# Zero padding of the last down-projection weight chunk, and completion tracking of the output stores per residual-row buffer

A Trainium2 kernel in raw Bass, reviewed for correctness before it was run.

## The reference

~~~python
import numpy as np
import jax
import jax.numpy as jnp
def _softmax(x, axis=-1):
    return jax.nn.softmax(x, axis=axis)
def _gelu(x):
    return jax.nn.gelu(x, approximate=True)
def _silu(x):
    return jax.nn.silu(x)
def _sigmoid(x):
    return jax.nn.sigmoid(x)
def _layernorm(x, axis=-1, eps=1e-05):
    m = jnp.mean(x, axis=axis, keepdims=True)
    v = jnp.var(x, axis=axis, keepdims=True)
    return (x - m) / jnp.sqrt(v + eps)
def _scatter_add(tgt, idx, src, axis=0):
    return tgt.at[idx].add(src)
def _segment_sum(src, seg, n):
    return jax.ops.segment_sum(src, seg, n)
kernel_name = 'mk_adaln_d1_jaxref_r4_08cac4'
def setup_inputs(seed: int=0):
    np.random.seed(seed)
    _w = jnp.asarray
    def _L0_attn_setup():
        import jax, jax.numpy as jnp
        import numpy as np
        ROPE_DIM = 64
        GN_GROUPS = 32
        GN_CHANNELS = 512
        GN_EPS = 1e-05
        def rope_rotate(x):
            T = x.shape[-2]
            inv_freq = 1.0 / 10000.0 ** (jnp.arange(0, ROPE_DIM, 2, dtype=jnp.float32) / ROPE_DIM)
            freqs = jnp.arange(T, dtype=jnp.float32)[:, None] * inv_freq[None, :]
            freqs = jnp.repeat(freqs, 2, axis=-1)
            cos, sin = (jnp.cos(freqs), jnp.sin(freqs))
            xr = x[..., :ROPE_DIM]
            x1, x2 = (xr[..., 0::2], xr[..., 1::2])
            rot = jnp.stack((-x2, x1), axis=-1).reshape(xr.shape)
            xr = xr * cos + rot * sin
            return jnp.concatenate([xr, x[..., ROPE_DIM:]], axis=-1)
        def group_norm_rows(x2d, weight, bias):
            N, Cc = x2d.shape
            xg = x2d.reshape(N, GN_GROUPS, Cc // GN_GROUPS)
            mu = xg.mean(-1, keepdims=True)
            var = xg.var(-1, keepdims=True)
            xn = ((xg - mu) * jax.lax.rsqrt(var + GN_EPS)).reshape(N, Cc)
            return xn * weight + bias
        def _reference_tuple_inner(X, S_n, W_Q, hh_b, gn_weight, gn_bias):
            B, T, _ = X.shape
            Q = jax.nn.relu(rope_rotate(X @ W_Q))
            H = jnp.tanh(Q + hh_b)
            C = H.shape[-1]
            out = group_norm_rows(H.reshape(-1, C), gn_weight, gn_bias).reshape(B, T, C)
            out = jnp.swapaxes(out, -2, -1).reshape(B, T, C)
            return (out, S_n)
        key = jax.random.key(seed)
        ks = jax.random.split(key, 4)
        B, T, I, C = (2, 1024, 512, 512)
        X = jax.random.normal(ks[0], (B, T, I), dtype=jnp.float32)
        S_n = jnp.zeros((B, C), dtype=jnp.float32)
        W_Q = jax.random.normal(ks[1], (I, C), dtype=jnp.float32) / I
        hh_b = jax.random.normal(ks[2], (C,), dtype=jnp.float32) * 0.02
        gn_weight = jnp.ones((C,), dtype=jnp.float32)
        gn_bias = jnp.zeros((C,), dtype=jnp.float32)
        return {'X': X, 'S_n': S_n, 'W_Q': W_Q, 'hh_b': hh_b, 'gn_weight': gn_weight, 'gn_bias': gn_bias}
    _L0_attn_in = _L0_attn_setup()
    def _L0_ffn_setup():
        import jax, jax.numpy as jnp
        import numpy as np
        HIDDEN = 512
        INTER = 1376
        LUT_SIZE = 16
        def _ghost_linear(x, idx, lut):
            w = lut[idx]
            return jnp.einsum('bsh,oh->bso', x, w)
        key = jax.random.key(seed)
        k_x, k_lut, k_g, k_u, k_d = jax.random.split(key, 5)
        x = jax.random.normal(k_x, (2, 1024, HIDDEN), dtype=jnp.float32)
        lut = jax.random.normal(k_lut, (LUT_SIZE,), dtype=jnp.float32) * 0.02
        gate_idx = jax.random.randint(k_g, (INTER, HIDDEN), 0, LUT_SIZE, dtype=jnp.int32)
        up_idx = jax.random.randint(k_u, (INTER, HIDDEN), 0, LUT_SIZE, dtype=jnp.int32)
        down_idx = jax.random.randint(k_d, (HIDDEN, INTER), 0, LUT_SIZE, dtype=jnp.int32)
        return {'x': x, 'lut': lut, 'gate_idx': gate_idx, 'up_idx': up_idx, 'down_idx': down_idx}
    _L0_ffn_in = _L0_ffn_setup()
    _L0_c = _w((lambda *s: np.random.randn(*s).astype(np.float32) * 0.05)(2, 512))
    _L0_wmod = _w((lambda *s: np.random.randn(*s).astype(np.float32) * 0.05)(512, 6 * 512) * 512 ** (-0.5))
    _d = {'L0_attn_X': _L0_attn_in['X'], 'L0_attn_S_n': _L0_attn_in['S_n'], 'L0_attn_W_Q': _L0_attn_in['W_Q'], 'L0_attn_hh_b': _L0_attn_in['hh_b'], 'L0_attn_gn_weight': _L0_attn_in['gn_weight'], 'L0_attn_gn_bias': _L0_attn_in['gn_bias'], 'L0_ffn_lut': _L0_ffn_in['lut'], 'L0_ffn_gate_idx': _L0_ffn_in['gate_idx'], 'L0_ffn_up_idx': _L0_ffn_in['up_idx'], 'L0_ffn_down_idx': _L0_ffn_in['down_idx'], 'L0_c': _L0_c, 'L0_wmod': _L0_wmod}
    _x0 = _d['L0_attn_X']
    _d['L0_attn_X'] = jax.random.normal(jax.random.fold_in(jax.random.key(seed), 1), (2, 2048, 512), dtype=_x0.dtype)
    del _x0
    return _d
def reference(L0_attn_X, L0_attn_S_n, L0_attn_W_Q, L0_attn_hh_b, L0_attn_gn_weight, L0_attn_gn_bias, L0_ffn_lut, L0_ffn_gate_idx, L0_ffn_up_idx, L0_ffn_down_idx, L0_c, L0_wmod):
    def _L0_attn_ref(X, S_n, W_Q, hh_b, gn_weight, gn_bias):
        import jax, jax.numpy as jnp
        import numpy as np
        ROPE_DIM = 64
        GN_GROUPS = 32
        GN_CHANNELS = 512
        GN_EPS = 1e-05
        def rope_rotate(x):
            T = x.shape[-2]
            inv_freq = 1.0 / 10000.0 ** (jnp.arange(0, ROPE_DIM, 2, dtype=jnp.float32) / ROPE_DIM)
            freqs = jnp.arange(T, dtype=jnp.float32)[:, None] * inv_freq[None, :]
            freqs = jnp.repeat(freqs, 2, axis=-1)
            cos, sin = (jnp.cos(freqs), jnp.sin(freqs))
            xr = x[..., :ROPE_DIM]
            x1, x2 = (xr[..., 0::2], xr[..., 1::2])
            rot = jnp.stack((-x2, x1), axis=-1).reshape(xr.shape)
            xr = xr * cos + rot * sin
            return jnp.concatenate([xr, x[..., ROPE_DIM:]], axis=-1)
        def group_norm_rows(x2d, weight, bias):
            N, Cc = x2d.shape
            xg = x2d.reshape(N, GN_GROUPS, Cc // GN_GROUPS)
            mu = xg.mean(-1, keepdims=True)
            var = xg.var(-1, keepdims=True)
            xn = ((xg - mu) * jax.lax.rsqrt(var + GN_EPS)).reshape(N, Cc)
            return xn * weight + bias
        def _reference_tuple_inner(X, S_n, W_Q, hh_b, gn_weight, gn_bias):
            B, T, _ = X.shape
            Q = jax.nn.relu(rope_rotate(X @ W_Q))
            H = jnp.tanh(Q + hh_b)
            C = H.shape[-1]
            out = group_norm_rows(H.reshape(-1, C), gn_weight, gn_bias).reshape(B, T, C)
            out = jnp.swapaxes(out, -2, -1).reshape(B, T, C)
            return (out, S_n)
        return _reference_tuple_inner(X, S_n, W_Q, hh_b, gn_weight, gn_bias)[0]
    def _L0_ffn_ref(x, lut, gate_idx, up_idx, down_idx):
        import jax, jax.numpy as jnp
        import numpy as np
        HIDDEN = 512
        INTER = 1376
        LUT_SIZE = 16
        def _ghost_linear(x, idx, lut):
            w = lut[idx]
            return jnp.einsum('bsh,oh->bso', x, w)
        gate = _ghost_linear(x, gate_idx, lut)
        up = _ghost_linear(x, up_idx, lut)
        h = jax.nn.silu(gate) * up
        return _ghost_linear(h, down_idx, lut)
    x = L0_attn_X
    mod = (_silu(L0_c) @ L0_wmod).reshape(L0_c.shape[0], 6, 1, -1)
    sa, ca, ga, sb, cb, gb = (mod[:, 0], mod[:, 1], mod[:, 2], mod[:, 3], mod[:, 4], mod[:, 5])
    ga = (2 * (ga >= 0) - 1) * jnp.maximum(jnp.abs(ga), 0.25)
    gb = (2 * (gb >= 0) - 1) * jnp.maximum(jnp.abs(gb), 0.25)
    h = _layernorm(x, axis=-1) * (1 + ca) + sa
    x = x + ga * _L0_attn_ref(h, L0_attn_S_n, L0_attn_W_Q, L0_attn_hh_b, L0_attn_gn_weight, L0_attn_gn_bias)
    h = _layernorm(x, axis=-1) * (1 + cb) + sb
    x = x + gb * _L0_ffn_ref(h, L0_ffn_lut, L0_ffn_gate_idx, L0_ffn_up_idx, L0_ffn_down_idx)
    return x
_drawn_inputs = setup_inputs
def setup_inputs(seed=0):
    import zlib
    import numpy as np
    out = dict(_drawn_inputs(seed))
    spreads = {'L0_attn_S_n': (0.0, 0.1),
     'L0_attn_gn_weight': (1.0, 0.2),
     'L0_attn_gn_bias': (0.0, 0.341)}
    factors = {}
    for name, (base, spread) in spreads.items():
        noise = np.random.default_rng([zlib.crc32(name.encode()), seed]).standard_normal(out[name].shape)
        drawn = base * np.exp(spread * noise) if base else spread * noise
        out[name] = jnp.asarray(drawn.astype(out[name].dtype))
    for name, factor in factors.items():
        out[name] = (out[name] * factor).astype(out[name].dtype)
    return out
~~~

## The kernel before

This version failed with a data race:

~~~text
RaceCondition: Single-core race (core 0)
WRITE(w_all) without proper synchronization with prior op WRITE(w_all) which is DVE instruction #984, but this WRITE is only synchronized with DVE instructions through #983.
Prior Instruction I-3037 : DVE TensorScalarPtr wait:S[dstep]>=335 out=[dt.float16@w_all_set+16384:[[33792, 128], [1, 512]]] in=[dt.float32@work_set:[[4096, 128], [1, 512]], 1] op0=AluOpType.mult reverse0=False op1=AluOpType.bypass reverse1=False apply_transpose=False is_tensor_scalar_addr=False is_scalar_tensor_tensor=False is_tensor_tensor_scan=False negate_second_output=False  update:S[w_hi]++1
Current Instruction I-3038 : DVE Memset out=[dt.uint32@w_all_set+1630208:[[16896, 32], [1, 256]]] mode=Const constant=0 
~~~

Parts that the change does not touch are left out, as marked.

~~~python
from contextlib import ExitStack, contextmanager
import numpy as np
import concourse.bass as bass
from concourse import mybir
F32 = mybir.dt.float32
F16 = mybir.dt.float16
I32 = mybir.dt.int32
ALU = mybir.AluOpType
ACT = mybir.ActivationFunctionType
AX = mybir.AxisListType.X
RMAX = bass.bass_isa.ReduceOp.max
P = 128
BATCH, T, C = 2, 2048, 512
BLK = 512
A = BLK // P
K = C // P
NB = T // BLK
F = 1376
J = -(-F // P)
F_LAST = F - (J - 1) * P
GRP, GSZ = 32, 16
ROPE = 64
S = 2
G = BATCH * NB // S
LUT = 16
EPS = 1e-5
RSQRT_SEED = float(0x5F3759DF)
EXP1 = float(1 << 23)
SA, CA, GA, SB, CB, GB = range(6)
NCH = 3 * J
AHEAD = 4
SPLIT = ((0, 0), (0, 1), (1, 0))
class Steps:
    def __init__(self, eng, sem):
        self.eng, self.sem, self.base, self.n = eng, sem, 0, 0
    def step(self, ins):
        ins.then_inc(self.sem, 1)
        self.n += 1
        self.eng.wait_ge(self.sem, self.base + self.n)
    @contextmanager
    def loop(self, first, end, per):
# ... lines 42 to 46 left out
        self.base, self.n = start + (end - first) * per, 0
def reach(eng, sem, value):
    if not isinstance(value, int) or value > 0:
        eng.wait_ge(sem, value)
def build(nc, x, wq, hh_b, gn_w, gn_b, lut, idx, c_t, wmod, cos, sin, out):
    x2_dram = nc.dram_tensor("x2_dram", (BATCH, NB, P, A * C), F32, kind="Internal").ap()
# ... lines 53 to 56 left out
    with ExitStack() as ctx:
        def sb(name, shape, dt):
            return ctx.enter_context(nc.sbuf_tensor(name, shape, dt))
        def sem(name):
            return ctx.enter_context(nc.semaphore(name))
        w_all = sb("w_all", [P, 2 * 3 * J * BLK], F16)
        W = [w_all[:, h * 3 * J * BLK:(h + 1) * 3 * J * BLK] for h in range(2)]
        MOD_AT = (0, 8, 16, 24, NCH + 16, NCH + 24)
        mod_w = [w_all[:, at * BLK:at * BLK + 2 * K * C].bitcast(F32).rearrange("p (k n) -> p k n", k=K)
                 for at in MOD_AT]
        hid = [sb(f"hid{h}", [P, J * S * BLK], F16) for h in range(2)]
        h2 = [sb(f"h2_{h}", [P, S, K, BLK], F16) for h in range(2)]
        work = sb("work", [P, 2 * A * C], F32)
        H = work[:, 0:A * C].rearrange("p (a n) -> p a n", a=A)
        hq_all = work[:, A * C:2 * A * C].bitcast(F16)
        hq = [hq_all[:, h * K * BLK:(h + 1) * K * BLK].rearrange("p (k n) -> p k n", k=K) for h in range(2)]
        R = [sb(f"R{i}", [P, A * C], F32) for i in range(2)]
        xa = sb("xa", [P, A, C], F32)
        h32 = sb("h32", [P, 2, BLK], F32)
        sq = sb("sq", [P, 2, BLK], F32)
        WQ = [sb(f"WQ{h}", [P, K, C], F16) for h in range(2)]
        cosT = sb("cosT", [P, T // P * (ROPE // 2)], F32)
        sinT = sb("sinT", [P, T // P * (ROPE // 2)], F32)
        hhS = sb("hhS", [P, C], F32)
        gaB = sb("gaB", [P, BATCH, C], F32)
        gbB = sb("gbB", [P, BATCH, C], F32)
        sg = sb("sg", [P, S, BLK], F32)
        ident = sb("ident", [P, P], F32)
        vec = sb("vec", [P, 5, K, BATCH], F32)
        gnw = sb("gnw", [P, K], F32)
        gnb = sb("gnb", [P, K], F32)
        cT = sb("cT", [P, K, BATCH], F32)
        lutS = sb("lutS", [P, LUT], F32)
        lutD = sb("lutD", [P, LUT // 2], F32)
        st = sb("st", [P, A, 6], F32)
        mv = sb("mv", [P, A, 2], F32)
        ls = sb("ls", [P, 5, A], F32)
        gs = sb("gs", [P, 4, A * GRP], F32)
        col = sb("col", [P, 16], F32)
        hd = sb("hd", [P, S, BLK], F32)
        ps = ctx.enter_context(nc.psum_tensor("ps", [P, 8 * BLK], F32))
        def bank(i):
            return ps[:, i * BLK:(i + 1) * BLK]
        GU, TB, QY = (0, 1, 2, 3), (4, 5), (6, 7)
        h2_flat = [h.rearrange("p s k n -> p (s k n)").bitcast(F32) for h in h2]
        def part(t, i):
            return t[:, i * BLK:(i + 1) * BLK]
        class Scratch:
            def __init__(self, idx, bit, mask, pairs):
                self.idx, self.bit = [i.bitcast(I32) for i in idx], [b.bitcast(I32) for b in bit]
                self.mask, self.pairs = [m.bitcast(I32) for m in mask], pairs
        in_attn = Scratch([part(h2_flat[0], i) for i in (0, 1)], [part(h2_flat[0], i) for i in (2, 3)],
                          [part(h2_flat[1], i) for i in (0, 1, 2)],
                          [[part(hid[i][:, :].bitcast(F32), g) for g in range(8)] for i in range(2)])
        in_ffn = Scratch([h32[:, i] for i in range(2)], [sq[:, i] for i in range(2)], [xa[:, i] for i in range(3)],
                         [[part(work, g) for g in range(8)], [part(R[g // 4], g % 4) for g in range(8)]])
        def scratch(early):
            return in_attn if early else in_ffn
        (c_wqmax, c_wqall, c_sq, c_isq, c_s, c_is, c_sh, c_kappa, c_kappa2, c_e, c_tmp) = \
            (col[:, i:i + 1] for i in range(11))
        x_in = sem("x_in"); x_in_h = sem("x_in_h"); rows_in = [sem("rows_in0"), sem("rows_in1")]
        wq_in = sem("wq_in"); const_in = sem("const_in"); rope_in = sem("rope_in")
        mod_in = [sem(f"mod_in{s}") for s in range(6)]
        idx_in = [sem("idx_in0"), sem("idx_in1")]
        x2_out = sem("x2_out"); y_out = sem("y_out")
        id_zero = sem("id_zero"); id_ready = sem("id_ready"); wq_all = sem("wq_all")
        dstep = sem("dstep")
        silu_c = sem("silu_c"); vec_mm = sem("vec_mm"); row_mm = sem("row_mm")
        vec_ready = sem("vec_ready"); row_ready = sem("row_ready")
        wq_max = sem("wq_max"); wq_ready = sem("wq_ready"); scales_ready = sem("scales_ready")
        ln_stats = sem("ln_stats"); xn_ready = sem("xn_ready"); xt_ready = sem("xt_ready")
        h32_ready = sem("h32_ready"); hi_ready = sem("hi_ready"); lo_ready = sem("lo_ready")
        q_ready = sem("q_ready"); q_taken = sem("q_taken"); pre_tanh = sem("pre_tanh"); tanh_ready = sem("tanh_ready")
        centered = sem("centered"); squared = sem("squared"); sq_summed = sem("sq_summed")
        g_ready = sem("g_ready"); gt_ready = sem("gt_ready"); x2_ready = sem("x2_ready")
        idx_used = sem("idx_used"); bit_ready = sem("bit_ready"); w_hi = sem("w_hi"); pairs_ready = sem("pairs_ready"); w_built = sem("w_built")
        gu_ready = sem("gu_ready"); silu_ready = sem("silu_ready"); hd_ready = sem("hd_ready")
        hid_hi_ready = sem("hid_hi_ready"); hid_ready = sem("hid_ready")
        y_ready = sem("y_ready"); o_ready = sem("o_ready")
        block = ctx.enter_context(nc.Block())
        LN_A = [0, 1, 2, 3, 8, 9, 10, 11]
        LN_B = [4, 5, 6, 7, 12, 13, 14, 15]
        R_A = [0, 1, 2, 3, 6, 7, 8, 9]
        R_D = [4, 5, 10, 11, 12, 13, 14, 15]
        @block.sync
        def _(sp):
            def load_x(src, m, tile=xa):
                reach(sp, xt_ready, K * m if tile is xa else 0)
                sp.dma_start(tile[:], src).then_inc(x_in if tile is xa else x_in_h, 16)
            def load_idx(w, par, early):
                reach(sp, idx_used, w - 1)
                sp.dma_start(scratch(early).idx[par], idx[w] if isinstance(w, int) else
                             idx[bass.ds(w, 1)].squeeze(0)).then_inc(idx_in[par], 16)
            def load_rows(r, src):
                sp.dma_start(R[r].rearrange("p (q n) -> p q n", q=A), src).then_inc(rows_in[r], 16)
            def rows_of_block(b, q):
                return x.rearrange("b (m p q) n -> b q p m n", p=P, q=A)[b, q]
            def x2_of_block(b, q):
                return x2_dram.rearrange("b m p (q n) -> b q p m n", q=A)[b, q]
            sp.dma_start(cT[:], c_t).then_inc(const_in, 16)
            sp.dma_start(lutS[:], lut.partition_broadcast(P)).then_inc(const_in, 16)
            sp.dma_start(hhS[:], hh_b.partition_broadcast(P)).then_inc(const_in, 16)
            sp.dma_start(gnw[:], gn_w).then_inc(const_in, 16)
            sp.dma_start(gnb[:], gn_b).then_inc(const_in, 16)
            load_x(x_toks[0, 0], 0)
            wq_f32 = hid[0][:, 0:2 * K * C].bitcast(F32).rearrange("p (k n) -> p k n", k=K)
            sp.dma_start(wq_f32, wq.rearrange("(k p) n -> p k n", p=P)).then_inc(wq_in, 16)
            mod_v = wmod.rearrange("(k p) (s n) -> s p k n", p=P, s=6)
            for s in (SA, CA, GA):
                sp.dma_start(mod_w[s], mod_v[s]).then_inc(mod_in[s], 16)
            sp.dma_start(cosT[:], cos).then_inc(rope_in, 16)
            sp.dma_start(sinT[:], sin).then_inc(rope_in, 16)
            load_rows(0, rows_of_block(0, 0))
            for s in (SB, CB, GB):
                sp.dma_start(mod_w[s], mod_v[s]).then_inc(mod_in[s], 16)
            load_idx(0, 0, True)
            load_idx(1, 1, True)
            for q in range(NB):
                if q + 1 < NB:
                    load_x(x_toks[0, q + 1], q + 1)
                    reach(sp, x2_out, 16 * q)
                    load_rows((q + 1) % 2, rows_of_block(0, q + 1))
                for i in range(2, AHEAD + 2):
                    if i == AHEAD + 1:
                        sp.wait_ge(x2_ready, K * (q + 1))
                        sp.dma_start(x2_of_block(0, q), R[q % 2].rearrange("p (q n) -> p q n", q=A)) \
                          .then_inc(x2_out, 16)
                    w = AHEAD * q + i
                    if w < AHEAD * NB:
                        load_idx(w, w % 2, True)
            sp.wait_ge(x2_out, 16 * NB)
            load_x(x2_rows[0, 0], LN_B[0])
            load_x(x2_rows[0, 1], LN_B[1], H)
            sp.wait_ge(lo_ready, K * (LN_B[1] + 1))
            for w in (AHEAD * NB, AHEAD * NB + 1):
                load_idx(w, w % 2, False)
            with sp.Fori(AHEAD * NB // 2 + 1, NCH // 2) as i:
                for par in range(2):
                    load_idx(2 * i + par, par, False)
            load_idx(NCH - 1, 0, False)
            def load_ffn_block(blk):
                load_x(x2_rows[blk // NB, blk % NB], LN_B[blk])
            def out_rows_of(g, s, first):
                blk = g * S + s
                with sp.Fori(first, first + A // 2) as q:
                    sp.wait_ge(o_ready, blk * A + q + 1)
                    sp.dma_start(out_rows[blk // NB, blk % NB, :, bass.ds(q, 1), :].squeeze(1),
                                 R[R_D[blk] % 2][:, bass.ds(q * C, C)]).then_inc(y_out, 16)
            def down_io(g):
                for s in range(S):
                    out_rows_of(g, s, 0)
                    if g + 1 < G and s == 0:
                        load_ffn_block((g + 1) * S + 1)
                    if g == 0 and s == 1:
                        load_x(x_toks[1, 0], LN_A[NB])
                    if g == 1 and s == 1:
                        load_ffn_block(3 * S)
                    out_rows_of(g, s, A // 2)
            def load_down_rows(g, s):
                blk = g * S + s
                if g >= 2:
                    sp.wait_ge(y_out, 16 * A * (blk - 1))
                load_rows(R_D[blk] % 2, x2_rows[blk // NB, blk % NB])
            for g in range(G):
                if g == 0:
                    sp.wait_ge(w_built, NCH)
                    load_ffn_block(S)
                if g == 1:
                    for q in range(NB):
                        n = NB + q
                        if q == 0:
                            sp.wait_ge(y_out, 16 * A * (S - 1))
                            load_rows(R_A[n] % 2, rows_of_block(1, 0))
                        if q + 1 < NB:
                            load_x(x_toks[1, q + 1], LN_A[n] + 1)
                            if q == 0:
                                sp.wait_ge(y_out, 16 * A * S)
                            reach(sp, x2_out, 16 * n)
                            load_rows(R_A[n + 1] % 2, rows_of_block(1, q + 1))
                        sp.wait_ge(x2_ready, K * (n + 1))
                        sp.dma_start(x2_of_block(1, q), R[R_A[n] % 2].rearrange("p (q n) -> p q n", q=A)) \
                          .then_inc(x2_out, 16)
                    sp.wait_ge(x2_out, 16 * BATCH * NB)
                    load_ffn_block(2 * S)
                for s in range(S):
                    load_down_rows(g, s)
                down_io(g)
            sp.wait_ge(y_out, 16 * A * BATCH * NB)
        @block.gpsimd
        def _(pool):
            nc.gpsimd.memset(ident[:], 0.0).then_inc(id_zero, 1)
            pool.wait_ge(id_zero, 1)
            nc.gpsimd.affine_select(out=ident[:], in_=ident[:], compare_op=ALU.not_equal, fill=1.0, base=0,
                                    pattern=[[-1, P]], channel_multiplier=1).then_inc(id_ready, 1)
            pool.wait_ge(wq_max, 1)
            nc.gpsimd.partition_all_reduce(c_wqall, c_wqmax, P, RMAX).then_inc(wq_all, 1)
            def split_lo(m, hi, lo):
                for k in range(K):
                    pool.wait_ge(hi_ready, K * m + k + 1)
                    nc.gpsimd.tensor_tensor(lo[:, k], h32[:, k % 2], hi[:, k], ALU.subtract).then_inc(lo_ready, 1)
            def table_lo(w, par, early):
                pool.wait_ge(w_hi, w + 1)
                hi, lo = (W[h][:, bass.ds(w * BLK, BLK)] for h in range(2))
                nc.gpsimd.tensor_tensor(lo, scratch(early).pairs[par][0], hi, ALU.subtract).then_inc(w_built, 1)
            split_lo(0, hq[0], hq[1])
            with pool.Fori(0, NB - 1) as q:
                table_lo(AHEAD * q, 0, True)
                split_lo(q + 1, hq[0], hq[1])
                for i in range(1, AHEAD):
                    table_lo(AHEAD * q + i, i % 2, True)
            for w in range(AHEAD * (NB - 1), AHEAD * NB):
                table_lo(w, w % 2, True)
            for s in range(S):
                split_lo(LN_B[s], h2[0][:, s], h2[1][:, s])
            with pool.Fori(AHEAD * NB // 2, NCH // 2) as i:
                for par in range(2):
                    table_lo(2 * i + par, par, False)
            table_lo(NCH - 1, 0, False)
            for g in range(G):
                if g == 1:
                    split_lo(LN_A[NB], hq[0], hq[1])
                    with pool.Fori(LN_A[NB] + 1, LN_A[2 * NB - 1] + 1) as m:
                        split_lo(m, hq[0], hq[1])
                if g + 1 < G:
                    for s in range(S):
                        split_lo(LN_B[(g + 1) * S + s], h2[0][:, s], h2[1][:, s])
        @block.scalar
        def _(act):
            def norm(m, x_=xa):
                act.wait_ge(ln_stats, m + 1)
                for a in range(A):
                    ins = nc.scalar.activation(x_[:, a], x_[:, a], ACT.Identity,
                                               bias=ls[:, 3, a:a + 1], scale=ls[:, 2, a:a + 1])
                ins.then_inc(xn_ready, 1)
            def affine(m, scale, shift, b, dest, dest_free):
                for k in range(K):
                    act.wait_ge(xt_ready, K * m + k + 1)
                    reach(act, lo_ready, K * m + max(k - 1, 0))
                    nc.scalar.activation(h32[:, k % 2], bank(TB[k % 2]), ACT.Identity,
                                         bias=vec[:, shift, k, b:b + 1], scale=vec[:, scale, k, b:b + 1]) \
                      .then_inc(h32_ready, 1)
                    act.wait_ge(h32_ready, K * m + k + 1)
# ... lines 299 to 313 left out
            def hid_hi(g, j, s):
                u = (g * J + j) * S + s
                act.wait_ge(hd_ready, u + 1)
                nc.scalar.activation(hid[0][:, bass.ds((j * S + s) * BLK, BLK)], hd[:, s], ACT.Copy) \
                  .then_inc(hid_hi_ready, 1)
            def pair_tables(w, par, early):
                act.wait_ge(bit_ready, w + 1)
                reach(act, w_built, w - 1)
                s_ = scratch(early)
                for g in range(8):
# ... lines 324 to 347 left out
            act.wait_ge(vec_ready, 2)
            act.wait_ge(w_built, AHEAD * NB)
            for s in range(S):
                norm(LN_B[s], H if s else xa)
# ... lines 352 to 359 left out
            tables_units(0)
            with act.Fori(1, (NCH - 1 - first) // 2) as j:
                tables_units(j)
            with act.Fori((NCH - 1 - first) // 2, J) as j:
                for s in range(S):
                    silu(0, j, s)
# ... lines 366 to 371 left out
            for g in range(G):
# ... lines 373 to 395 left out
                if g + 1 < G:
                    for s in range(S):
                        blk = (g + 1) * S + s
                        norm(LN_B[blk])
                        affine(LN_B[blk], CB, SB, blk // NB, h2[0][:, s], lambda: None)
        @block.vector
        def _(dve):
            steps = Steps(dve, dstep)
            step = steps.step
            v = nc.vector
# ... lines 406 to 414 left out
            def stats(m, x_=xa):
                if x_ is xa:
                    late = not isinstance(m, int) or m > LN_B[1]
                    dve.wait_ge(x_in, 16 * m + (0 if late else 16))
                else:
                    dve.wait_ge(x_in_h, 16)
                for a in range(A):
                    ins = v.bn_stats(st[:, a], x_[:, a])
# ... lines 423 to 426 left out
                step(ins)
                reach(dve, xn_ready, m)
                step(v.tensor_scalar(ls[:, 0], mv[:, :, 1], EPS, None, ALU.add))
                rsqrt(ls[:, 0], ls[:, 1], ls[:, 2])
                v.scalar_tensor_tensor(ls[:, 3], mv[:, :, 0], -1.0, ls[:, 2], ALU.mult, ALU.mult) \
                 .then_inc(ln_stats, 1)
            def rope_relu(n, q, a):
                reach(dve, pre_tanh, A * n + a)
                dve.wait_ge(q_ready, A * n + a + 1)
                Q = bank(QY[a % 2])
                half = ROPE // 2
                at = (q * A + a) * half
                cs, sn = cosT[:, bass.ds(at, half)], sinT[:, bass.ds(at, half)]
                Qr = Q[:, 0:ROPE].rearrange("p (i e) -> p e i", e=2)
                rot2 = gs2[:, 0:ROPE].rearrange("p (i e) -> p e i", e=2)
# ... lines 442 to 452 left out
            def center(n, a):
                dve.wait_ge(tanh_ready, A * n + a + 1)
                Hg = H[:, a].rearrange("p (g e) -> p g e", e=GSZ)
                sums = gs[:, 0, a * GRP:(a + 1) * GRP]
# ... lines 457 to 460 left out
            def sum_squares(n, a):
                dve.wait_ge(squared, A * n + a + 1)
                v.tensor_reduce(gs[:, 1, a * GRP:(a + 1) * GRP], sq[:, a % 2].rearrange("p (g e) -> p g e", e=GSZ),
                                axis=AX, op=ALU.add).then_inc(sq_summed, 1)
            def group_scale(n, b):
                dve.wait_ge(sq_summed, A * n + A)
                step(v.tensor_scalar(gs[:, 1], gs[:, 1], 1.0 / GSZ, EPS, ALU.mult, ALU.add))
                rsqrt(gs[:, 1], gs[:, 2], gs[:, 3])
# ... lines 469 to 474 left out
            def rows_ready(n, b, r, loads):
                dve.wait_ge(rows_in[r], 16 * loads)
                for k in range(K):
                    Rk = R[r][:, k * C:(k + 1) * C]
                    ins = v.scalar_tensor_tensor(Rk, gaB[:, b], gnb[:, k:k + 1], Rk, ALU.mult, ALU.add)
                step(ins)
            def residual(n, r):
                for k in range(K):
                    Rk = R[r][:, k * C:(k + 1) * C]
                    dve.wait_ge(gt_ready, K * n + k + 1)
                    v.scalar_tensor_tensor(Rk, bank(TB[k % 2]), gnw[:, k:k + 1], Rk, ALU.mult, ALU.add) \
                     .then_inc(x2_ready, 1)
# ... lines 487 to 490 left out
            def low_bit(w, par, early):
                dve.wait_ge(idx_in[par], 16 * ((w - par) // 2 + 1) if isinstance(w, int) else 8 * (w - par) + 16)
                s_ = scratch(early)
                v.tensor_scalar(s_.bit[par], s_.idx[par], 1, None, ALU.bitwise_and).then_inc(bit_ready, 1)
            def build_chunk(w, par, early, more=True):
# ... lines 496 to 499 left out
                if more:
                    low_bit(w + 1, 1 - par, early)
                dve.wait_ge(idx_used, w + 1)
                dve.wait_ge(pairs_ready, w + 1)
                g = s_.pairs[par]
                for level, span in ((0, 1), (1, 2), (2, 4)):
# ... lines 506 to 508 left out
                    step(ins)
                v.tensor_scalar(W[0][:, bass.ds(w * BLK, BLK)], g[0], 1.0, None, ALU.mult).then_inc(w_hi, 1)
            def hidden(g, j, s):
                u = (g * J + j) * S + s
                reach(dve, hid_ready, u - 1)
                dve.wait_ge(silu_ready, u + 1)
                v.scalar_tensor_tensor(hd[:, s], bank(GU[2 * s + 1]), c_kappa, sg[:, s], ALU.mult, ALU.mult) \
                 .then_inc(hd_ready, 1)
            def hid_lo(g, j, s):
                u = (g * J + j) * S + s
                dve.wait_ge(hid_hi_ready, u + 1)
                at = bass.ds((j * S + s) * BLK, BLK)
                v.tensor_tensor(hid[1][:, at], hd[:, s], hid[0][:, at], ALU.subtract).then_inc(hid_ready, 1)
            def down_out(g, s, q, b, par):
                d = (g * S + s) * A + q
                r = R_D[g * S + s] % 2
                dve.wait_ge(y_ready, d + 1)
                step(v.scalar_tensor_tensor(hd[:, par], bank(QY[par]), c_kappa2, gbB[:, b], ALU.mult, ALU.mult))
                Rq = R[r][:, bass.ds(q * C, C)]
                v.tensor_tensor(Rq, hd[:, par], Rq, ALU.add).then_inc(o_ready, 1)
            dve.wait_ge(const_in, 80)
            gs2 = gs[:, 2]
            def magnitude(dst, src):
# ... lines 532 to 553 left out
            wq_s = hid[1][:, 0:2 * K * C].bitcast(F32)
            dve.wait_ge(wq_in, 16)
            magnitude(wq_s, wq_f32)
            v.tensor_reduce(c_wqmax, wq_s, axis=AX, op=ALU.max).then_inc(wq_max, 1)
            stats(0)
            dve.wait_ge(wq_all, 1)
            exponent(c_e, c_wqall, 60, 186)
            field(c_sq, c_e, -1, 264)
# ... lines 562 to 565 left out
            v.tensor_tensor(WQ[1].rearrange("p k n -> p (k n)"), wq_s, WQ[0].rearrange("p k n -> p (k n)"),
                            ALU.subtract).then_inc(wq_ready, 1)
            vps = bank(QY[1])[:, 0:5 * K * BATCH].rearrange("p (s k b) -> p s k b", s=5, k=K)
            def gate_of(dst, src, tmp, tmp2):
                v.tensor_scalar(tmp, src, 0.0, 2.0, ALU.is_ge, ALU.mult)
                magnitude(tmp2, src)
                step(v.tensor_scalar(tmp2, tmp2, 0.25, None, ALU.max))
                return v.scalar_tensor_tensor(dst, tmp, 1.0, tmp2, ALU.subtract, ALU.mult)
            dve.wait_ge(vec_mm, 1)
            v.tensor_copy(vec[:, SA], vps[:, SA])
            v.tensor_scalar(vec[:, CA], vps[:, CA], 1.0, None, ALU.add)
            gv = vps[:, GA].rearrange("p k b -> p (k b)")
            gate_of(vec[:, GA].rearrange("p k b -> p (k b)"), gv, gs[:, 0, 0:K * BATCH], gs[:, 1, 0:K * BATCH]) \
                .then_inc(vec_ready, 1)
            for b in range(BATCH):
                dve.wait_ge(row_mm, b + 1)
                step(gate_of(gaB[:, b], bank(GU[b]), hd[:, 0], hd[:, 1]))
            dve.wait_ge(rope_in, 32)
            low_bit(0, 0, True)
            def attn_block(q, half, last):
                w = AHEAD * q
                if not last:
                    stats(q + 1)
                build_chunk(w, 0, True)
                group_norm(q, q)
                group_scale(q, 0)
                build_chunk(w + 1, 1, True)
                rows_ready(q, 0, half, (q - half) // 2 + 1)
                residual(q, half)
                for i in range(2, AHEAD):
                    build_chunk(w + i, i % 2, True, not last or i + 1 < AHEAD)
            attn_block(0, 0, False)
            attn_block(1, 1, False)
            attn_block(2, 0, False)
            attn_block(3, 1, True)
            dve.wait_ge(vec_mm, 2)
            v.tensor_copy(vec[:, SB], vps[:, SB])
            v.tensor_scalar(vec[:, CB], vps[:, CB], 1.0, None, ALU.add).then_inc(vec_ready, 1)
            for b in range(BATCH):
                dve.wait_ge(row_mm, BATCH + b + 1)
                step(gate_of(gbB[:, b], bank(GU[2 + b]), hd[:, 0], hd[:, 1]))
            stats(LN_B[0])
            stats(LN_B[1], H)
            first = AHEAD * NB
            low_bit(first, 0, False)
            def tables_unit(j, s, lo):
                build_chunk(first + 2 * j + s, s % 2, False)
                hidden(0, j, s)
                if lo:
                    hid_lo(0, j - (1 - s), 1 - s)
            tables_unit(0, 0, False)
            tables_unit(0, 1, True)
            with steps.loop(1, (NCH - 1 - first) // 2, 6) as j:
                for s in range(S):
                    tables_unit(j, s, True)
            build_chunk(NCH - 1, 0, False, False)
            for h in range(2):
                if h:
                    dve.wait_ge(w_built, NCH)
                ins = v.memset(W[h][F_LAST:P, (NCH - 1) * BLK:], 0.0)
            ins.then_inc(w_built, 1)
            with steps.loop((NCH - 1 - first) // 2, J, 0) as j:
                for s in range(S):
                    hidden(0, j, s)
                    hid_lo(0, j - (1 - s), 1 - s)
            hid_lo(0, J - 1, 1)
            def gate_units(g, first, end):
                with steps.loop(first, end, 0) as j:
                    for s in range(S):
                        hidden(g, j, s)
                        hid_lo(g, j, s)
            for g in range(G):
                b = g * S // NB
                if g == 1:
                    stats(LN_A[NB])
                    gate_units(g, 0, 2)
                    def attn_unit(q, i):
                        j = 2 + 2 * q + i // S
                        hidden(g, j, i % S)
                        hid_lo(g, j, i % S)
                    def attn_block(q, half, last):
                        n, m = NB + q, LN_A[NB] + q
                        if not last:
                            stats(m + 1)
                        group_norm(n, q)
                        attn_unit(q, 0)
                        group_scale(n, 1)
                        rows_ready(n, 1, half, (R_A[NB] + q - half) // 2 + 1)
                        attn_unit(q, 1)
                        residual(n, half)
                        attn_unit(q, 2)
                        attn_unit(q, 3)
                    for q in range(NB):
                        attn_block(q, q % 2, q == NB - 1)
                    gate_units(g, 2 + 2 * NB, J)
                if g > 1:
                    gate_units(g, 0, J)
                for s in range(S):
                    blk, nxt = g * S + s, (g + 1) * S + s
                    if g + 1 < G:
                        stats(LN_B[nxt])
                    dve.wait_ge(rows_in[R_D[blk] % 2], 16 * (R_D[blk] // 2 + 1))
                    with steps.loop(0, A // 2, 2) as i:
                        for par in range(2):
                            down_out(g, s, 2 * i + par, b, par)
        @block.tensor
        def _(pe):
            def transpose_x(m, a_blocks, x_=xa):
                pe.wait_ge(xn_ready, m + 1)
                for k in range(K):
                    if k < 2:
                        reach(pe, h32_ready, K * m)
                        reach(pe, x2_ready, K * a_blocks)
                    else:
                        pe.wait_ge(h32_ready, K * m + k - 1)
                    for a in range(A):
                        ins = nc.tensor.transpose(bank(TB[k % 2])[:, a * P:(a + 1) * P],
                                                  x_[:, a, k * P:(k + 1) * P], ident[:])
                    ins.then_inc(xt_ready, 1)
            def project(n, m, y_before):
                pe.wait_ge(lo_ready, K * (m + 1))
# ... lines 687 to 704 left out
            def gate_up(g, j, s):
                u = (g * J + j) * S + s
                reach(pe, hd_ready, u - 1)
                for t in range(2):
                    for k in range(K):
                        for i, (wp, hp) in enumerate(SPLIT):
                            at = (2 * j + t) * BLK + k * P
                            ins = nc.tensor.matmul(bank(GU[2 * s + t]), W[wp][:, bass.ds(at, P)], h2[hp][:, s, k],
                                                   start=(k == 0 and i == 0), stop=(k == K - 1 and i == 2))
                ins.then_inc(gu_ready, 1)
            def down(g, s, q, par):
                d = (g * S + s) * A + q
                reach(pe, o_ready, d - 1 if g or s or par else d)
                for j in range(J):
                    for i, (wp, hp) in enumerate(SPLIT):
                        at = (j * S + s) * BLK + q * P
                        w_at = (2 * J + j) * BLK
                        ins = nc.tensor.matmul(bank(QY[par]), hid[hp][:, bass.ds(at, P)], W[wp][:, w_at:w_at + BLK],
                                               start=(j == 0 and i == 0), stop=(j == J - 1 and i == 2))
                ins.then_inc(y_ready, 1)
            def mod_vec(sections, slot):
                for s in sections:
                    pe.wait_ge(mod_in[s], 16)
                    for kb in range(K):
                        at = (slot(s) * K + kb) * BATCH
                        for k in range(K):
                            ins = nc.tensor.matmul(bank(QY[1])[:, at:at + BATCH], mod_w[s][:, k, kb * P:(kb + 1) * P],
                                                   cT[:, k], start=k == 0, stop=k == K - 1)
                ins.then_inc(vec_mm, 1)
            def mod_row(s, first):
                pe.wait_ge(mod_in[s], 16)
                for b in range(BATCH):
                    for k in range(K):
                        ins = nc.tensor.matmul(bank(GU[first + b]), cT[:, k, b:b + 1].broadcast_to((P, P)),
# ... lines 739 to 757 left out
            for g in range(G):
                if g == 0:
# ... lines 760 to 764 left out
                    with pe.Fori(1, J) as j:
                        pe.wait_ge(w_built, 2 * j + 2)
                        for s in range(S):
                            gate_up(g, j, s)
                    pe.wait_ge(w_built, NCH + 1)
                else:
                    pe.wait_ge(lo_ready, K * (LN_B[S * g + 1] + 1))
# ... lines 772 to 804 left out
_INS = {"x": "L0_attn_X", "wq": "L0_attn_W_Q", "hh_b": "L0_attn_hh_b", "lut": "L0_ffn_lut", "wmod": "L0_wmod"}
def chunks(gate_idx, up_idx, down_idx):
# ... lines 807 to 810 left out
    down = padded(np.ascontiguousarray(down_idx.T)).reshape(J, P, K * P)
    gate_up = np.stack([by_channel(gate_idx), by_channel(up_idx)], axis=1).reshape(2 * J, P, BLK)
    return np.concatenate([gate_up, down])
def rope_tables():
# ... lines 815 to 820 left out
def kernel(**inputs):
# ... lines 822 to 826 left out
    a["gn_w"], a["gn_b"] = by_part(inputs["L0_attn_gn_weight"]), by_part(inputs["L0_attn_gn_bias"])
    a["c_t"] = np.ascontiguousarray(np.asarray(inputs["L0_c"]).reshape(BATCH, K, P).transpose(2, 1, 0))
    a["idx"] = chunks(*(np.asarray(inputs[f"L0_ffn_{n}_idx"]) for n in ("gate", "up", "down")))
    a["cos"], a["sin"] = rope_tables()
    aps = {k: nc.dram_tensor(f"{k}_dram", v.shape, mybir.dt.from_np(v.dtype), kind="ExternalInput").ap()
           for k, v in a.items()}
    out = nc.dram_tensor("out_dram", (BATCH, T, C), F32, kind="ExternalOutput").ap()
# ... lines 834 to 837 left out
~~~

## The change

The last down-projection chunk holds only 96 real channels, so partitions 96 to 127 of both its fp16 halves are zeroed. This now happens after the first group's hidden units, behind one wait that shows both halves to be written. The output stores now count on one semaphore per `R` buffer, so a reload of a buffer waits for exactly the stores that read that buffer. The final wait checks both counters.

~~~diff
--- before.py
+++ after.py
@@ -117,9 +117,9 @@
         x_in = sem("x_in"); x_in_h = sem("x_in_h"); rows_in = [sem("rows_in0"), sem("rows_in1")]
         wq_in = sem("wq_in"); const_in = sem("const_in"); rope_in = sem("rope_in")
         mod_in = [sem(f"mod_in{s}") for s in range(6)]
         idx_in = [sem("idx_in0"), sem("idx_in1")]
-        x2_out = sem("x2_out"); y_out = sem("y_out")
+        x2_out = sem("x2_out"); y_out = [sem("y_out0"), sem("y_out1")]
         id_zero = sem("id_zero"); id_ready = sem("id_ready"); wq_all = sem("wq_all")
         dstep = sem("dstep")
         silu_c = sem("silu_c"); vec_mm = sem("vec_mm"); row_mm = sem("row_mm")
         vec_ready = sem("vec_ready"); row_ready = sem("row_ready")
@@ -200,9 +200,9 @@
                 blk = g * S + s
                 with sp.Fori(first, first + A // 2) as q:
                     sp.wait_ge(o_ready, blk * A + q + 1)
                     sp.dma_start(out_rows[blk // NB, blk % NB, :, bass.ds(q, 1), :].squeeze(1),
-                                 R[R_D[blk] % 2][:, bass.ds(q * C, C)]).then_inc(y_out, 16)
+                                 R[R_D[blk] % 2][:, bass.ds(q * C, C)]).then_inc(y_out[R_D[blk] % 2], 16)
             def down_io(g):
                 for s in range(S):
                     out_rows_of(g, s, 0)
                     if g + 1 < G and s == 0:
@@ -214,9 +214,9 @@
                     out_rows_of(g, s, A // 2)
             def load_down_rows(g, s):
                 blk = g * S + s
                 if g >= 2:
-                    sp.wait_ge(y_out, 16 * A * (blk - 1))
+                    sp.wait_ge(y_out[R_D[blk] % 2], 16 * A * (blk // 2))
                 load_rows(R_D[blk] % 2, x2_rows[blk // NB, blk % NB])
             for g in range(G):
                 if g == 0:
                     sp.wait_ge(w_built, NCH)
@@ -224,14 +224,14 @@
                 if g == 1:
                     for q in range(NB):
                         n = NB + q
                         if q == 0:
-                            sp.wait_ge(y_out, 16 * A * (S - 1))
+                            sp.wait_ge(y_out[R_A[n] % 2], 16 * A)
                             load_rows(R_A[n] % 2, rows_of_block(1, 0))
                         if q + 1 < NB:
                             load_x(x_toks[1, q + 1], LN_A[n] + 1)
                             if q == 0:
-                                sp.wait_ge(y_out, 16 * A * S)
+                                sp.wait_ge(y_out[R_A[n + 1] % 2], 16 * A)
                             reach(sp, x2_out, 16 * n)
                             load_rows(R_A[n + 1] % 2, rows_of_block(1, q + 1))
                         sp.wait_ge(x2_ready, K * (n + 1))
                         sp.dma_start(x2_of_block(1, q), R[R_A[n] % 2].rearrange("p (q n) -> p q n", q=A)) \
@@ -240,9 +240,10 @@
                     load_ffn_block(2 * S)
                 for s in range(S):
                     load_down_rows(g, s)
                 down_io(g)
-            sp.wait_ge(y_out, 16 * A * BATCH * NB)
+            for r in range(2):
+                sp.wait_ge(y_out[r], 16 * A * BATCH * NB // 2)
         @block.gpsimd
         def _(pool):
             nc.gpsimd.memset(ident[:], 0.0).then_inc(id_zero, 1)
             pool.wait_ge(id_zero, 1)
@@ -618,18 +619,17 @@
             with steps.loop(1, (NCH - 1 - first) // 2, 6) as j:
                 for s in range(S):
                     tables_unit(j, s, True)
             build_chunk(NCH - 1, 0, False, False)
-            for h in range(2):
-                if h:
-                    dve.wait_ge(w_built, NCH)
-                ins = v.memset(W[h][F_LAST:P, (NCH - 1) * BLK:], 0.0)
-            ins.then_inc(w_built, 1)
             with steps.loop((NCH - 1 - first) // 2, J, 0) as j:
                 for s in range(S):
                     hidden(0, j, s)
                     hid_lo(0, j - (1 - s), 1 - s)
             hid_lo(0, J - 1, 1)
+            dve.wait_ge(w_built, NCH)
+            for h in range(2):
+                ins = v.memset(W[h][F_LAST:P, (NCH - 1) * BLK:], 0.0)
+            ins.then_inc(w_built, 1)
             def gate_units(g, first, end):
                 with steps.loop(first, end, 0) as j:
                     for s in range(S):
                         hidden(g, j, s)
~~~

## The check

The check is the build for the chip, then a run in the instruction-level simulator with its race detector on. The run must end, and the outputs must be finite and agree with the reference within bounds. The ways it can end:

A. it passes
B. a data race: two accesses to the same memory (SBUF, PSUM or DRAM) that nothing orders, a PSUM bank conflict among them
C. a semaphore race: a wait that different increments can meet, or an increment or clear that is not ordered with a wait and can change what the wait sees
D. deadlock or hang: instructions wait on each other for ever, whether the build finds the cycle, the simulator stops, or the run times out
E. NaN or inf turns up in an output or on the way
F. wrong values: finite, but they differ from the reference by more than the check allows
G. a read of memory that was never written or still holds another tile's data, or an access out of bounds
H. the build refuses the kernel: no space, an operand or instruction that the hardware rules do not allow, or a check of the builder such as low-precision accumulation
I. the chip stops the program with an error

## The review, before the run

**Memset against the table writes.** The old race was the DVE write of `W[0]` chunk 32 followed by a DVE memset with no wait between them. Both memsets now follow `dve.wait_ge(w_built, NCH)`. Pool makes the 33rd increment in `table_lo(NCH - 1, 0, False)`, after `pool.wait_ge(w_hi, w + 1)` with w = 32. The DVE write (`w_hi`), the Pool read of `hi` and the Pool write of `lo` are therefore all ordered before either memset. The two memsets touch disjoint halves.

**Memset against PE reads.** `gate_up` reads chunks 0 to 21. `down` reads chunk 32 only after `pe.wait_ge(w_built, NCH + 1)`. That increment sits on the second memset, and the first precedes it in the same in-order queue. `norm` and `rows_ready` already rely on the same pattern.

**Deadlock from the later position.** DVE now runs `hidden` for j = 8..10 and the last `hid_lo` before the increment. Those need `gate_up`, whose waits are `2 * j + 2`, at most 22. PE asks for 34 only after that loop. SP asks for 33, and the visible ACT waits are `w - 1` and 16. No cycle appears.

**Two incrementers of `w_built`.** DVE adds its one only after observing 33, so no wait at or below 33 can be met by it. 34 is reached in one way only.

**Step counter.** The memsets do not use `step`, and the moved-past loop has `per` = 0, so `dstep` arithmetic is unchanged.

**`y_out` counts.** `R_D % 2` is 0,1,0,1,0,1,0,1, so block blk uses `R[blk % 2]`. Each block adds 4 × 16 = 64.
- Group 1, q = 0: `R_A[4] % 2` = 0 and `R_A[5] % 2` = 1. Each waits for 64, which is all of block 0 or block 1 on its own counter. Nothing else has been issued there.
- Groups 2 and 3: the wait is 64 × (blk // 2) = 128 or 192. Exactly that many stores of that parity have been issued, since both `load_down_rows` precede `down_io(g)`.
- End: 256 on each counter, four blocks each.

Every wait needs the full issued total, so no mix of partial DMA increments can meet it. The old shared counter allowed such a mix.

**Group 1 down rows.** `load_down_rows(1, s)` has no `y_out` wait. The preceding `sp.wait_ge(x2_out, 16 * BATCH * NB)` covers the attention stores that last used both buffers.

**DVE against reloads of `R`.** Each store waits for `o_ready` of its row, so a completed store implies that DVE's add into that slice is done. `rows_in` counts match: load numbers 4, 6, 10 give waits for 3, 4, 6 loads.

**Scratch reuse after the tables.** `xa`, `h32`, `R` and `work` hold table scratch. SP reloads `xa` and `R` only after `w_built` 33. ACT reuses `h32` after `ln_stats`, and `hq` after transposes that PE issues past its wait for 34.

**`hd` reuse.** `down_out` writes `hd` after `y_ready`, which follows PE's use of the hidden halves. The next group's `hidden` comes after the following row's `step` wait.

**`x_in` counts.** One LN_B load goes to `x_in_h`, so late loads wait for 16·m: m = 6 needs 96, and six loads have been issued.

**Shapes and numerics.** `F_LAST` = 1376 − 1280 = 96, so the memset covers 32 partitions from 96. The padded gate and up channels are finite and meet zero down weights. The hi/lo split arithmetic is unchanged.

**Least trusted.** Group 0's `down` and the batch-1 attention interleaved with group 1 lie beyond the point where the previous run stopped. Part of their PE and ACT order is not shown, notably the handover of the `QY` and `TB` banks. The visible semaphores around them are consistent.

Chances: A 0.68, B 0.12, C 0.05, D 0.05, E 0.01, F 0.05, G 0.02, H 0.01, I 0.01.

Forecast: A

## The result

The version passed the check.

## Why

The earlier run decides the first point. It stopped at a DVE memset that was ordered only through DVE instruction #983, while instruction #984 had written the same bytes.

The offsets name the place. In the write, `w_all_set+16384` is fp16 element 32 × 512, which is chunk 32 of `W[0]`. In the memset, 1630208 = 96 × 16896 + 8192 uint32 words, which is partition 96 of the same chunk. So the pair is the `W[0]` write that ends `build_chunk(NCH - 1, 0, False, False)` and the first trip of `for h in range(2)`. In that trip `if h:` skipped the wait.

**Why the memsets are ordered now.** `dve.wait_ge(w_built, NCH)` stands before both.
- Pool makes 16 early and 17 late increments, 33 in all, and DVE adds its own only after this wait. So 33 means that every `table_lo` is done.
- The last `table_lo` waited on `pool.wait_ge(w_hi, w + 1)` with w = 32, and the DVE write raises `w_hi`. One wait thus covers the DVE write of `W[0]`, the Pool read of it and the Pool write of `W[1]`.
- A wait on `w_hi` alone would have been a slip. It covers the DVE write but neither Pool access, so Pool's subtraction could write `W[1]` over the zeros.

**Why PE reads the zeros.** `ins` ends as the second memset, so its increment is the 34th. It stands behind the first memset in one in-order queue, and PE holds `pe.wait_ge(w_built, NCH + 1)` before `down`. An increment on the first memset would have left the second unordered against PE.

**Why the move does not hang.** In code order, DVE now has the last `hidden` trips before the wait. PE has the `gate_up` loop, with waits up to 22, before its wait for 34. The gate and up units need nothing that the memset releases.

**Why the store counters hold.** `R_D[blk] % 2` equals blk % 2. A block adds 4 × 16 = 64 to its own counter.
- Group 1 waits for 64 on each counter, with one block of that parity issued.
- Groups 2 and 3 wait for 128 and 192, with two and three blocks issued.
- The end waits for 256, with four issued.

Each wait asks for the whole issued total. On the old shared counter not every wait did. In group 1 one waited for 64 with eight stores, 128, already issued, so stores of block 1 could make up part of the 64 while a store from `R[0]` was still reading. The Trainium skill's page on DMA bandwidth and descriptors describes that hazard for DMAs in flight on one semaphore. Keeping the old value `16 * A * (blk - 1)` on the split counters would have hung at blk = 4. It asks for 192 where 128 had been issued.

**Not settled.** The earlier run stopped before the `y_out` waits of group 1 and later, so whether the detector would have refused the shared counter is not run. Moving only the wait, with the memsets left before the loop, is also not run; by the code it would order the same accesses. Part of the PE and ACT code is left out, and only the pass speaks for it.

## On a chip

Nothing shown ran on a chip, so real timing and the agreement of the activation functions there stay open. By the skill's DMA page the up to 16 engines of a DMA finish independently; the new `y_out` waits ask for full totals and so do not depend on the order in which they finish.

## The review in hindsight

The review was right. The step that decided it was following one wait back through two engines: 33 on `w_built` implies the last `table_lo`, which implies `w_hi`, which implies the DVE write that the earlier run named. It also compared each `y_out` wait with what had been issued at that point, rather than only with what was needed.

One closure is incomplete. "The next group's `hidden` comes after the following row's `step` wait" covers `hd[:, 0]` only. The last row of a group uses `hd[:, 1]`, and no `step` wait follows it inside `down_out`. From group 2 on, the order comes from `hid_lo(g, j, s)` for s = 0. Its `dve.wait_ge(hid_hi_ready, u + 1)` rests on a DVE instruction issued after that last read, and it stands before the `hidden` that writes `hd[:, 1]`. The conclusion holds by another line than the one given.

## What to carry to other kernels

When two DVE instructions write the same bytes, look for a wait or an explicit drain that covers the first, and check every trip of a loop whose wait is conditional; the earlier run failed on the trip without one. One wait on the last link of a chain can cover several engines, if each link waited on the one before. When several DMAs are in flight on one semaphore, compare each wait with the total issued by then: a wait for less than that total can be met by parts of different transfers.
